# A change to a kernel

A Trainium2 kernel in raw Bass. Each change is traced through the code before it is run; then its result is given, and at the end why.

## The inputs

The reference program's inputs, by name, type and shape:

~~~text
x: float32 [8, 256, 128]
ctx_1024: float32 [8, 1601, 128]
itok_BxSx64_0_2047: int32 [8, 256, 64]
L0_xattn_Wq: float32 [128, 128]
L0_xattn_bq: float32 [128]
L0_xattn_Wkv: float32 [128, 256]
L0_xattn_bkv: float32 [256]
L0_xattn_Wo: float32 [128, 128]
L0_xattn_bo: float32 [128]
L0_ffn_w1: float32 [8, 352, 128]
L0_ffn_w2: float32 [8, 128, 352]
L0_ffn_w3: float32 [8, 352, 128]
L0_ffn_new_w1: float32 [1, 352, 128]
L0_ffn_new_w2: float32 [1, 128, 352]
L0_ffn_new_w3: float32 [1, 352, 128]
L0_ffn_gate_weight: float32 [8, 128]
L0_ffn_new_gate_weight: float32 [1, 128]
L0_ffn_gate_bias: float32 [1]
L1_xattn_W_q: float32 [128, 128]
L1_xattn_W_kv_down: float32 [128, 128]
L1_xattn_W_kv_up: float32 [256, 128]
L1_xattn_W_out: float32 [128, 128]
L1_ffn_gate_w: float32 [8, 128]
L1_ffn_w_gate: float32 [8, 128, 176]
L1_ffn_w_up: float32 [8, 128, 176]
L1_ffn_w_down: float32 [8, 176, 128]
L1_ffn_sw_gate: float32 [128, 176]
L1_ffn_sw_up: float32 [128, 176]
L1_ffn_sw_down: float32 [176, 128]
L1_ffn_shared_gate_w: float32 [1, 128]
~~~

## The kernel

This version passes the check below. Parts that the changes do not touch are left out, as marked.

~~~python
import numpy as np
import concourse.bass as bass
from concourse import mybir
from contextlib import ExitStack
P = 128
NB, NQ, D = 8, 256, 128
NS = NQ // P
NK = 1601
NK1 = 256
# ... lines 10 to 15 stand in the diff
KC1 = NK1 // P
V1 = HD + 1
QPART = (0, 1, 2, 0, 1, 0)
# ... lines 19 to 24 left out
NE = 9
# ... lines 26 to 29 left out
NEG, BIG = -1e30, 3e38
NPS = 6
NHID = 6
NCW = 5
NBANK = 7
QW, QG = 8, 4
QD = 32
TWO_ONES = float(np.array([1.0, 1.0], np.float32).view(np.uint16)[1::2].copy().view(np.float32)[0])
# ... lines 38 to 45 stand in the diff
          Wq1, Wd1, Wu1, Wout1, gw1, wg, wu, wd, swg, swu, swd, sgw, out):
    f32, bf16, i32, u32 = mybir.dt.float32, mybir.dt.bfloat16, mybir.dt.int32, mybir.dt.uint32
# ... lines 48 to 51 left out
    with ExitStack() as es:
        def sb(name, shape, dt=f32):
            return es.enter_context(nc.sbuf_tensor(name, shape, dt))
# ... lines 55 to 62 left out
        gT = [sb("gT0", [P, NE]), sb("gT1", [P, NE])]
        w1T, w3T, w2T = sb("w1T", [P, F0]), sb("w3T", [P, F0]), sb("w2T", [P, NC0, D])
# ... lines 65 to 86 stand in the diff
        kf0 = [big[:, 1280 * n:1280 * n + 512] for n in range(4)]
        kpart0 = [[big[:, 1280 * n + 512 + 256 * t:1280 * n + 768 + 256 * t].bitcast(bf16) for t in range(3)] for n in range(4)]
        kst = sb("kst", [P, NP, NK + 1], bf16)
        k1st = sb("k1st", [P, NP, NK1], bf16)
        vaug = [sb(f"vaug{k}", [P, KC, H, V1]) for k in range(2)]
        v1_all = sb("v1_all", [P, KC1 * H * V1 + QD - V1])
# ... lines 93 to 96 left out
        qst = sb("qst", [P, NS, H, SLOT], bf16)
# ... lines 98 to 101 left out
        probs = sb("probs", [P, NPS, 512])
        hid = sb("hid", [P, NHID, NQ])
        hid_all = hid[:, :, :].rearrange("p n q -> p (n q)")
        iota_i = hid_all[:, 0:P].bitcast(i32)
# ... lines 106 to 116 left out
        cntT = [sb("cntT", [P, KC1, NQ]), sq_nat[:, 0:4, :].rearrange("p a b -> p (a b)").rearrange("p (c q) -> p c q", c=KC1)]
# ... lines 118 to 131 left out
        ob = psum("ob", 512)
        acc = ob[:, NQ:2 * NQ]
        quarter = [um[:, 512 * k:512 * (k + 1)] for k in range(NBANK)]
# ... lines 135 to 141 left out
        f_psum, f_read, m_psum, u_read = (sem(n) for n in ("f_psum", "f_read", "m_psum", "u_read"))
        nm_ready, m_ready, pv_done, oT_ready, at_ready = (sem(n) for n in ("nm_ready", "m_ready", "pv_done", "oT_ready", "at_ready"))
        m1_ready, mulp, at1_ready = (sem(n) for n in ("m1_ready", "mulp", "at1_ready"))
# ... lines 145 to 161 left out
        class Steps:
            def __init__(self, eng, s):
                self.eng, self.s, self.n = eng, s, 0
            def do(self, ins):
                self.n += 1
                ins.then_inc(self.s, 1)
# ... lines 168 to 188 left out
        for c in range(0, NC0, 4):
            own = range(c, min(c + 4, NC0))
            n = rows(c, F0)
            stage("w2T", w2T[0:n, c:own[-1] + 1, :].rearrange("p c d -> p (c d)"), [w2_nat[:, k * P:k * P + n] for k in own], (w2_in, 16 * 2))
        def stage_kind(g):
# ... lines 194 to 205 stand in the diff
            return (0, u) if u < NC0 else (1, u - NC0)
        def chunk_rows(u):
            l, c = layer(u)
            return rows(c, F0) if l == 0 else P
        def owners(u):
            l, c = layer(u)
            first, last = c * P // WIDTH[l], min((c * P + P - 1) // WIDTH[l], NE - 1)
# ... lines 213 to 224 left out
        F_NEED = {"s0": 1, "s1": 1, "ctx": 1, "key": 1, "val": 1, "lat": 1, "kv1": 1, "all0": 1, "all1": 1, "w1": 1, "sta": 1, "key0": 1, "q1x": 1, "c1x": 1}
        M_NEED = {"part": 2, "pair1": 2, "xT4": 1, "pq0": 1, "mq": 1, "aT0": 1, "o0": 1, "xT1": 1, "gate0": 1, "xT2": 1, "pq1": 1,
# ... lines 227 to 232 stand in the diff
        R = Y0 + CL * NC0 + AT["turn"]
        EARLY, FIRST = int(AT["early"]), int(AT["first"])
        SIDE = int(AT["side"])
        def order():
            at = []
            def put(t, kind, b, n=0):
                at.append((t + SHIFT.get((kind, n), 0.0), len(at), kind, b, n))
            def part_at(b, k):
                own, prep = R * b, R * (b - 1)
                if b == 0:
                    return AT["b_part"] + 0.5 * k if k < FIRST else own + AT["pf"] + AT["pfs"] * (k - FIRST)
# ... lines 244 to 250 stand in the diff
                for n in range(4):
                    put(prep + AT["ctx"] + AT["ctxs"] * n, "ctx", b, n)
                    put(prep + AT["key"] + AT["keys"] * n, "key", b, n)
# ... lines 254 to 258 left out
                put(prep + Y0 + AT["lat"], "lat", b)
                for n in range(2):
                    put(prep + AT["all0"] + AT["all0s"] * n, "all0", b, n)
# ... lines 262 to 275 stand in the diff
                    put(own + 2 * AT["dfs"] * n + AT["eq"], "eq", b, n)
                    put(own + 2 * AT["dfs"] * n + AT["cnt"], "cnt", b, n)
                put(own + AT["kk1"], "key", b, 4)
# ... lines 279 to 290 left out
                    weights = own + Y1 + C1 * (tiles[NT_L1 - 1][2][0] - NC0 - AT["cl1n"]) + 0.01 * (n - NT_L1 + 1) if b < NB - 1 else 0.0
                    put(max(own + Y0 + CL * (tiles[n][2][0] - AT["cl0"]), own + XL + AT["ct0"] + 0.01 * (n - NT_L1 + 1), weights), "cl", b, n)
# ... lines 293 to 297 left out
                step = AT["pair"] if b < NB - 1 else AT["pairl"]
                first, back, chunk, each = chain + AT["pair0"], chain, chain + Y1, C1
                if b == NB - 2:
# ... lines 301 to 309 stand in the diff
                    put(chunk + each * v, "gu", b, NC0 + v)
                    put(chunk + each * v + AT["hd"], "hd", b, NC0 + v)
                    put(chunk + each * v + AT["cm"], "cm", b, NC0 + v)
                    put(chunk + each * v + AT["dk1"], "dk", b, NC0 + v)
                for n in range(NT_L1):
                    put(max(chunk + each * (tiles[n][2][0] - NC0 - AT["cl1n"]), back + AT["ct1"] + 0.01 * (n + 1)), "cl", b, n)
# ... lines 316 to 349 left out
        for kind, b in {ev[:2] for ev in EV}:
            own = [ev[2] for ev in EV if ev[:2] == (kind, b) and (kind != "part" or ev[2] % PARTS == PARTS - 1)]
            assert own == sorted(own) or kind in ("sta", "std", "cl")
        turn, users, loads = {}, {}, {}
        for kind in ("gu", "hd", "cm", "dk", "cl", "acc"):
# ... lines 355 to 359 left out
                users["cl", ev[1], tile_of[ev[2]]] = turn[ev] + 1
# ... lines 361 to 379 left out
        fill, slot, rel, place, u_free, serial = {}, {}, {}, {}, {}, {}
# ... lines 381 to 437 left out
        def _(sp):
            def load_ctx0(n):
                c0, c1 = 4 * n, min(4 * n + 4, KC - 1)
# ... lines 441 to 496 left out
            for ev in EV:
# ... lines 498 to 516 left out
                elif kind == "key0":
                    c0, w = MMAX * n, min(MMAX, NK - n * MMAX)
# ... lines 519 to 521 left out
                elif kind == "key":
                    nkey += 1
                    c0, w = (MMAX * n, min(MMAX, NK - n * MMAX)) if n < 4 else (0, NK1)
# ... lines 525 to 533 left out
                elif kind == "rel1":
# ... lines 535 to 539 left out
                    for term in range(NT):
                        src = k1_parts[KPART[term]].rearrange("(a h d) k -> h d a k", h=2, d=HD)
                        for hh in range(2):
                            r = SLOT * hh + HD * term
                            sp.dma_start(k1st[r:r + HD, :, :], src[hh]).then_inc(k1st_in, 16)
                elif kind == "rel":
                    if n == 0:
                        if b == 0:
                            sp.wait_ge(key0_out, 16 * 3 * 4)
                            sp.wait_ge(kst_one, 1)
                            sp.wait_ge(kst_half, 1)
# ... lines 551 to 557 stand in the diff
                            r = SLOT * hh + HD * term
                            sp.dma_start(kst[r:r + HD, 2 * n:2 * n + 2, 0:NK], src[hh, :, 2 * n:2 * n + 2, :]).then_inc(kst_in[n], 16)
                elif kind in ("ct0", "ct1"):
                    l = int(kind[-1])
                    sp.wait_ge(u_read, rel[ev] + 1)
                    if b >= 1:
                        sp.wait_ge(hw_ready, users["cl", b - 1, (len(tiles), NT_L1)[l] - 1])
# ... lines 565 to 579 left out
        def _(pe):
# ... lines 581 to 583 left out
            def context_T(bank, g):
                for c in range(4 * g, min(4 * g + 4, KC)):
                    kn = rows(c, NK)
# ... lines 587 to 600 left out
            def all_queries(bank, q, half):
                for k in range(8):
# ... lines 603 to 615 stand in the diff
                    pe.wait_ge(f_read, f_free[ev])
                if u_free[ev] > 0:
                    pe.wait_ge(u_read, u_free[ev])
                return quarter[place[ev][0]]
            def max_part(b, k):
# ... lines 621 to 624 left out
                if k % (4 * PARTS) == 0:
                    pe.wait_ge(f_read, fill["all0", b, p // 4] + 1)
                free_bank(("part", b, k))
                own = [quarter[q] for q in place["part", b, k]]
                n = min(KM, NK - j * KM)
                for hh in range(2):
                    o = SLOT * hh
# ... lines 632 to 665 stand in the diff
                own = [quarter[q] for q in place["pair1", b, p]]
                if p == 0:
                    pe.wait_ge(k1st_in, 16 * 2 * NT * (b + 1))
                    pe.wait_ge(u_read, rel["mq", b, 0] + 1)
                pe.wait_ge(f_read, fill["all1", b, p // 4] + 1)
                for hh in range(2):
                    pe.matmul(own[hh], identb[:, :], maskq[:, :, :].rearrange("p s k -> p (s k)"), start=True, stop=False)
                for s in range(NS):
                    for hh in range(2):
                        o = SLOT * hh
# ... lines 676 to 703 stand in the diff
                n = chunk_rows(u)
                if c == 0:
                    pe.wait_ge(u_read, rel[("xT1", "xT3")[l], b, 0] + 1)
# ... lines 707 to 714 left out
                pe.matmul(g[0:n, NQ:2 * NQ], wb, xnT[l][:, :], start=True, stop=True).then_inc(gu_ready, 1)
# ... lines 716 to 733 left out
            for ev in EV:
# ... lines 735 to 785 left out
                elif kind == "val":
                    bank = free_bank(ev)
                    pe.wait_ge(f_read, fill["ctx", b, n] + 1)
                    for c in range(4 * n, min(4 * n + 4, KC)):
                        kn = rows(c, NK)
                        m = pe.matmul(bank[0:kn, (c % 4) * P:(c % 4 + 1) * P], ctxT[:, c * P:c * P + kn], wkv_sb[:, D:2 * D], start=True, stop=True)
                    m.then_inc(f_psum, 1)
                elif kind == "lat":
# ... lines 794 to 796 left out
                    pe.matmul(bank[:, 0:NK1], wd1T[:, :], ctxT[:, 0:NK1], start=True, stop=True).then_inc(f_psum, 1)
                elif kind == "kv1":
# ... lines 799 to 801 left out
                    m.then_inc(f_psum, 1)
                elif kind == "all0":
                    bank = free_bank(ev)
                    pe.wait_ge(qst_ready, b + 1)
# ... lines 806 to 816 stand in the diff
                    pe.wait_ge(onehot_ready, NCNT * b + n + 1)
                    for q in range(QW):
                        m = pe.matmul(cnt[:, q, :], onehot[:, n % 2, q, :], idx_c[:, QW * n + q, :], start=True, stop=True)
                    m.then_inc(m_psum, 1)
                elif kind == "xT4":
                    bank = free_bank(ev)
                    pe.wait_ge(ln_ready, norm_no("n4", b))
                    halves_T(bank, lambda s: xn[:, s, :])
                    pe.wait_ge(idxf_ready, b + 1)
                    pe.transpose(bank[:, NQ:NQ + P], idx_f[:, :, :].rearrange("p s k -> p (s k)"), ident[:, :]).then_inc(m_psum, 1)
# ... lines 827 to 851 left out
                elif kind == "gate0":
# ... lines 853 to 856 left out
                    gate(bank, 0).then_inc(m_psum, 1)
                elif kind == "pq1":
# ... lines 859 to 861 left out
                    pe.wait_ge(u_read, rel["xT2", b, 0] + 1)
                    project(bank, xnT[0], wq1T[:, :]).then_inc(m_psum, 1)
                elif kind == "all1":
                    bank = free_bank(ev)
                    pe.wait_ge(qst1_ready, b + 1)
                    all_queries(bank.bitcast(bf16), qst1, n).then_inc(f_psum, 1)
                elif kind == "pair1":
# ... lines 869 to 876 stand in the diff
                    weigh1(b, n)
                elif kind in ("c1", "c1x"):
                    bank = free_bank(ev)
                    pe.wait_ge(f_read, fill["w1", b, n] + 1)
                    combine(bank, oT1).then_inc((m_psum, f_psum)[kind == "c1x"], 1)
                elif kind == "aT1":
                    bank = free_bank(ev)
                    pe.wait_ge(at1_ready, b + 1)
                    halves_T(bank, lambda s: att1[:, s, :, :].rearrange("p h d -> p (h d)")).then_inc(m_psum, 1)
# ... lines 886 to 891 left out
                elif kind == "gate1":
                    bank = free_bank(ev)
                    pe.wait_ge(u_read, rel["xT3", b, 0] + 1)
                    gate(bank, 1).then_inc(m_psum, 1)
        @block.scalar
        def _(act):
            def copy(o, i):
                return act.activation(o, i, ACT.Copy)
            act.wait_ge(pre_dve, 11)
            copy(veps[:, :, :], neg_half[:, :, :]).then_inc(act_warm, 1)
            act.wait_ge(wkv_in, 16 * 2)
            for ev in EV:
                kind, b, n = ev
                if kind in F_NEED:
                    e = fill[ev]
# ... lines 907 to 914 stand in the diff
                    own_banks = um[:, :].rearrange("p (h k) -> p h k", k=512)[0:kn, place[ev][0]:place[ev][-1] + 1, 0:w]
                    k = (2 * own) % NPS
                    act.activation(probs[0:kn, k:k + 2, 0:w], own_banks, ACT.Exp).then_inc(f_read, 1)
                elif kind == "gu":
# ... lines 919 to 922 left out
                    act.activation(hid[0:nr, own % NHID, :], quarter[place[ev][0]][0:nr, 0:NQ], ACT.Silu).then_inc(th_ready, 1)
                elif kind == "rel" and b == 0:
# ... lines 925 to 928 left out
                    for term in range(NT):
                        src = k_parts[0, KPART[term]].rearrange("(a h d) k -> h d a k", h=2, d=HD)
                        r = SLOT + HD * term
# ... lines 932 to 939 stand in the diff
                elif kind == "ctx":
                    w = min(MMAX, NK - n * MMAX)
                    copy(ctxT[:, n * MMAX:n * MMAX + w], bank[:, 0:w]).then_inc(f_read, 1)
                elif kind == "key":
# ... lines 944 to 950 left out
                    else:
                        copy(kf[:, 0:w], bank[:, 0:w]).then_inc(kf_ready, 1)
                    act.wait_ge(kf_ready, c)
# ... lines 954 to 969 stand in the diff
                    copy(dst, bank[0:height, 0:w]).then_inc(f_read, 1)
                elif kind == "key0":
                    w = min(MMAX, NK - n * MMAX)
                    act.activation(kf0[n][:, 0:w], bank[:, 0:w], ACT.Identity, bias=bk_col[:, 0:1]).then_inc(key0_f, 1)
                    act.wait_ge(key0_f, n + 1).then_inc(f_read, 1)
                    copy(kpart0[n][0][:, 0:w], kf0[n][:, 0:w]).then_inc(key0_high, 1)
                elif kind == "val":
                    nc_ = min(4, KC - 4 * n)
                    kn = rows(4 * n, NK)
                    copy(vaug[b % 2][0:kn, 4 * n:4 * n + nc_, :, 0:HD],
                         bank[0:kn, 0:nc_ * P].rearrange("p (c h d) -> p c h d", c=nc_, h=H)).then_inc(f_read, 1)
                elif kind == "lat":
                    copy(cT[:, :], bank[:, 0:NK1]).then_inc(f_read, 1)
                elif kind == "kv1":
                    copy(v1aug[:, :, :, 0:HD], bank[:, 0:NK1].rearrange("p (c h d) -> p c h d", c=KC1, h=H)).then_inc(f_read, 1)
                elif kind == "all0":
                    copy(qa[:, 4 * n:4 * n + 4, :, :].rearrange("p a s q -> p (a s q)"), bank.bitcast(bf16)).then_inc(f_read, 1)
                elif kind == "all1":
# ... lines 988 to 1002 stand in the diff
                    act.activation(le[:, :, :], lz[:, :, :], ACT.Exp).then_inc(le_ready, 1)
        @block.vector
        def _(dve):
# ... lines 1006 to 1024 left out
            def routing(l, b, st):
# ... lines 1026 to 1050 left out
                                          wtop[:, :, :].rearrange("p s t -> p (s t)").unsqueeze(2).to_broadcast([P, 2 * NS, n]), ALU.mult))
                if l == 1:
                    st.do(dve.reciprocal(cw[1][:, :, 8:9], lz[:, :, 8:9]))
# ... lines 1054 to 1060 stand in the diff
                                         in0=bank[:, 0:NQ].rearrange("p (s n) -> p s n", s=NS), scalar=SCALE,
                                         in1=bqs[:, :].unsqueeze(1).to_broadcast([P, NS, D]), op0=ALU.mult, op1=ALU.add).then_inc(u_read, 1)
                dve.wait_ge(u_read, rel["pq0", b, 0] + 1)
                st.wait()
                high_parts(qst, st).then_inc(qres_ready, 1)
            def gate_scores1(bank, st):
# ... lines 1067 to 1069 left out
                dve.tensor_tensor(lz[:, :, 0:8], g[:, :, 0:8], lneg[:, :].unsqueeze(2).to_broadcast([P, NS, 8]), ALU.add).then_inc(u_read, 1)
# ... lines 1071 to 1085 left out
            for ev in EV:
                kind, b, n = ev
                X = xs[b % 3]
                if kind in M_NEED:
                    bank = quarter[place[ev][0]]
                    pair = um[:, :].rearrange("p (h k) -> p h k", k=512)[:, place[ev][0]:place[ev][-1] + 1, :]
# ... lines 1092 to 1099 left out
                elif kind == "part":
# ... lines 1101 to 1108 left out
                    if n % PARTS == PARTS - 1:
                        dve.wait_ge(u_read, rel[ev] + 1)
                        if own >= 2:
                            dve.wait_ge(m_ready, own - 1)
                        dve.tensor_reduce(nm[:, p % 2, :, :].rearrange("p s h -> p (s h)"), mx[:, p % 2, :, :, :].rearrange("p s h j -> p (s h) j"),
                                          AX, ALU.min).then_inc(nm_ready, 1)
                elif kind == "hd":
# ... lines 1116 to 1118 left out
                    dve.tensor_tensor(h, h, g[0:nr, NQ:2 * NQ], ALU.mult).then_inc(u_read, 1)
                elif kind == "acc":
                    dve.wait_ge(dn_done, 1 + turn["dk", b, NC0 - 1 if n == 0 else NCH - 1])
                    dve.tensor_tensor(X[:, :, :], acc.rearrange("p (s d) -> p s d", s=NS), X[:, :, :], ALU.add).then_inc(acc_read, 1)
# ... lines 1123 to 1141 stand in the diff
                elif kind == "std":
                    dst = stages[n][0]
# ... lines 1144 to 1162 left out
                elif kind == "xT4":
                    if b >= 1:
                        dve.wait_ge(idxc_ready, b)
                    dve.tensor_copy(idx_t[:, :], bank[:, NQ:NQ + P]).then_inc(idxt_ready, 1)
                    dve.tensor_copy(xqT[:, :], bank[:, 0:NQ]).then_inc(u_read, 1)
# ... lines 1168 to 1180 stand in the diff
                elif kind in ("o0", "o1"):
                    if kind == "o0":
                        dve.wait_ge(xb_ready, b + 1)
                    dve.tensor_tensor(X[:, :, :], bank[:, 0:NQ].rearrange("p (s d) -> p s d", s=NS), X[:, :, :], ALU.add).then_inc(u_read, 1)
                elif kind in ("xT1", "xT2"):
                    dve.tensor_copy(xnT[0][:, :], bank[:, 0:NQ]).then_inc(u_read, 1)
                elif kind == "xT3":
                    dve.tensor_copy(xnT[1][:, :], bank[:, 0:NQ]).then_inc(u_read, 1)
# ... lines 1189 to 1204 left out
                elif kind == "msk":
                    dve.wait_ge(u_read, rel["cnt", b, NCNT - 1] + 1)
                    dve.tensor_scalar(maskT[:, :, :], cntT[b % 2][:, :, :], 0.0, NEG, ALU.is_equal, ALU.mult).then_inc(mask_ready, 1)
                elif kind == "mq":
                    dve.tensor_copy(maskq[:, :, :].rearrange("p s k -> p (s k)"), bank.bitcast(bf16)[:, 0:NS * NK1]).then_inc(u_read, 1)
                elif kind == "pq1":
# ... lines 1211 to 1213 left out
                    dve.wait_ge(u_read, rel[ev] + 1)
                    st.wait()
                    high_parts(qst1, st).then_inc(qres1_ready, 1)
# ... lines 1217 to 1224 stand in the diff
                                      AX, ALU.max, negate=True).then_inc(u_read, 1)
        @block.gpsimd
        def _(pool):
# ... lines 1228 to 1230 left out
            def next_indices(b, st):
                pool.wait_ge(idxt_ready, b + 1)
                if b >= 1:
                    pool.wait_ge(m_psum, slot["cnt", b - 1, NCNT - 1] + 1)
# ... lines 1235 to 1261 left out
            st.wait()
            pool.affine_select(out=ident[:, :], in_=ident[:, :], compare_op=ALU.not_equal, fill=1.0, base=0,
# ... lines 1264 to 1275 stand in the diff
            pool.wait_ge(pre_dve, 11)
            for ev in EV:
                kind, b, n = ev
                X = xs[b % 3]
                if kind == "part" and n % PARTS == PARTS - 1:
                    p = n // PARTS
                    pool.wait_ge(nm_ready, NP * b + p + 1)
                    max_parts(qst, nm[:, p % 2, :, :], p, m_ready, NP * b + p + 1, st)
                elif kind == "cm":
                    own, nr = turn[ev], chunk_rows(n)
                    cl = "cl", b, tile_of[n]
# ... lines 1287 to 1354 left out
~~~

## The check

Each version is built for the chip and then run in the instruction-level simulator with its race detector on. The run must end, and the outputs must be finite and agree with the reference within bounds. A version can fail by a data race, a semaphore race, a deadlock, NaN or inf, wrong values, a read of memory that it has not written, or a refusal by the build. The simulator fills memory that was never written with NaN and refuses most reads of bytes that still belong to an earlier tile.

## Change 1, to the kernel above

~~~diff
--- before.py
+++ after.py
@@ -10,6 +10,7 @@
 NIDX = 64
 H, HD = 16, 8
 NP = H // 2
+NF = H // 4
 SLOT = 64
 KC = (NK + P - 1) // P
 KLAST = NK - (KC - 1) * P
@@ -38,8 +39,8 @@
 NM = 4
 KM = (NK + NM - 1) // NM
 MMAX = 512
-AT = {'cl': 0.75, 'cl1': 0.712, 'y1': -0.194, 'y0': 0.0, 'turn': 2.741, 'early': 32, 'first': 8, 'side': 1, 'p0': 1.03, 'p0s': 1.139, 'pf': -2.842, 'pfs': 0.697, 'px': -0.045, 'pxs': 1.201, 'psn': 6.134, 'ldx': 6.705, 'ldc': 2, 'ctx': 1.722, 'ctxs': 3, 'key': 20.43, 'keys': 5.896, 'val': 1.841, 'vals': 1.977, 'rel': 46.109, 'rel3': 7.976, 'n4': 35.264, 'n4a': 37.737, 'xT4': 40.416, 'pq0': 45.686, 'idx': 53.412, 'lat': 14.631, 'all0': 50.235, 'all0s': 0.854, 'q00': -0.617, 'q0': -3.597, 'w0': 2.361, 'ev0': 1.123, 'c0': 2.45, 'dfs': 1.5, 'df': 0.6, 'eq': 3.407, 'cnt': 5.833, 'kk1': 47.116, 'kv1': 48.342, 'nm0': 2.517, 'aT0': 3.214, 'o0': 4.015, 'n1': 4.1, 'n1a': 5.081, 'xT1': 6.202, 'gate0': 6.258, 'le0': 7.981, 'rt0': 8.969, 'msk': 5.445, 'mq': 12.77, 'hd': 0.663, 'n2': 0.43, 'n2a': 1.906, 'xT2': 2.481, 'pq1': 3.678, 'all1': 6.973, 'pair0': 8.803, 'pair': 4.232, 'pairl': 1.336, 'pair1': -0.133, 'q1': 1.982, 's1': 3.149, 'mu': 3.717, 'w1': 4.923, 'c1': 6.247, 'nm1': 47.2, 'aT1': 48.3, 'o1': 48.455, 'n3': 49.3, 'n3a': 50.296, 'xT3': 51.126, 'gate1': 52.618, 'le1': 53.007, 'rt1': 53.285, 'ct0': 10.321, 'ct1': 56.388, 'cm': 1.4, 'dk0': 3.2, 'dk1': 4.2, 'cl0': 2.0, 'cl1n': 1.651, 'b_ctx': 3.028, 'b_key': 1.5, 'b_val': -37.284, 'b_n4': -49.5, 'b_n4a': -47.678, 'b_xT4': -47.547, 'b_pq0': -46.6, 'b_all0': -37.556, 'b_ldw': 2.2, 'b_ldw2': 33.683, 'b_idx': -29.495, 'b_lat': -36.0, 'b_w1': 23.127, 'b_w1s': 1.95, 'b_sq': 36.0, 'b_w2': 42.939, 'b_w2s': 1.387, 'b_part': -20.0, 'b_pre': -46.9, 'b_ldc1': -31.95, 'z_rel1': 25.333, 'z_kv1': 29.559, 'z_mq': 30.079, 'z_pair0': -6.339, 'z_pair': 3.0, 'z_back': -24.258, 'z_chunk': 0.422, 'z_each': 0.489}
-SHIFT = {('cnt', 11): -0.621, ('part', 44): 0.293, ('part', 45): 0.198, ('part', 26): -0.337, ('cnt', 14): -0.483, ('df', 28): -0.156, ('df', 7): 0.309, ('df', 8): 0.309, ('w1', 1): -0.211, ('pair1', 7): 0.319, ('part', 3): -0.1, ('part', 57): -0.306, ('key', 3): -0.019, ('cnt', 12): -0.118, ('mu', 2): -0.526, ('dk', 25): -0.13, ('eq', 6): -0.334, ('eq', 14): 0.727, ('c0', 6): 0.325}
+AT = {'cl': 0.75, 'cl1': 0.712, 'y1': -0.194, 'y0': 0.0, 'turn': 2.741, 'early': 32, 'first': 16, 'side': 1, 'p0': 1.03, 'p0s': 1.139, 'pf': -2.842, 'pfs': 0.697, 'px': -0.045, 'pxs': 0.92, 'psn': 6.134, 'ldx': 6.705, 'ldc': 2, 'ctx': 1.722, 'ctxs': 3, 'key': 20.43, 'keys': 5.896, 'val': 1.841, 'vals': 1.977, 'rel': 46.109, 'rel3': 7.976, 'n4': 35.264, 'n4a': 37.737, 'xT4': 40.416, 'pq0': 45.686, 'idx': 53.412, 'lat': 14.631, 'all0': 50.235, 'all0s': 0.854, 'q00': -0.617, 'q0': -3.597, 'w0': 2.361, 'ev0': 1.123, 'c0': 2.45, 'dfs': 1.5, 'df': 0.6, 'eq': 3.407, 'cnt': 5.833, 'kk1': 47.116, 'kv1': 48.342, 'nm0': 2.517, 'aT0': 3.214, 'o0': 4.015, 'n1': 4.1, 'n1a': 5.081, 'xT1': 6.202, 'gate0': 6.258, 'le0': 7.981, 'rt0': 8.969, 'msk': 5.445, 'mq': 12.77, 'hd': 0.663, 'n2': 0.43, 'n2a': 1.906, 'xT2': 2.481, 'pq1': 3.678, 'all1': 6.973, 'pair0': 8.803, 'pair': 4.232, 'pairl': 1.336, 'pair1': -0.133, 'q1': 1.982, 's1': 3.149, 'mu': 3.717, 'w1': 4.923, 'c1': 6.247, 'nm1': 47.2, 'aT1': 48.3, 'o1': 48.455, 'n3': 49.3, 'n3a': 50.296, 'xT3': 51.126, 'gate1': 52.618, 'le1': 53.007, 'rt1': 53.285, 'ct0': 10.321, 'ct1': 56.388, 'cm': 1.4, 'dk0': 3.2, 'dk1': 4.2, 'cl0': 2.0, 'cl1n': 1.651, 'b_ctx': 3.028, 'b_key': 1.5, 'b_val': -37.284, 'b_n4': -49.5, 'b_n4a': -47.678, 'b_xT4': -47.547, 'b_pq0': -46.6, 'b_all0': -37.556, 'b_ldw': 2.2, 'b_ldw2': 33.683, 'b_idx': -29.495, 'b_lat': -36.0, 'b_w1': 23.127, 'b_w1s': 1.95, 'b_sq': 36.0, 'b_w2': 42.939, 'b_w2s': 1.387, 'b_part': -20.0, 'b_pre': -46.9, 'b_ldc1': -31.95, 'z_rel1': 25.333, 'z_kv1': 29.559, 'z_mq': 30.079, 'z_pair0': -6.339, 'z_pair': 3.0, 'z_back': -24.258, 'z_chunk': 0.422, 'z_each': 0.489, 's1c': 0.5}
+SHIFT = {}
 def rows(c, total):
     return min(P, total - c * P)
 def build(nc, x, ctx_in, itok, Wq, bq, Wkv, bkv, Wo, bo, w1, w2, w3, nw1, nw2, nw3, gw, ngw, gb,
@@ -65,22 +66,22 @@
         wg_sb, wu_sb, wd_sb = sb("wg_sb", [P, NC1 * P]), sb("wu_sb", [P, NC1 * P]), sb("wd_sb", [P, NC1, D])
         sq_nat = sb("sq_nat", [P, 5, P])
         ident, identb = sb("ident", [P, P]), sb("identb", [P, P], bf16)
-        iota_f, iotab = sb("iota_f", [P, P]), sb("iotab", [P, P], bf16)
-        comb = sb("comb", [P, 2 * V1])
+        iota_f, iotab = sb("iota_f", [P, 16]), sb("iotab", [P, P], bf16)
+        comb = sb("comb", [P, 4 * V1])
         xs = [sb(f"x{k}", [P, NS, D]) for k in range(3)]
         xn = sb("xn", [P, NS, D])
         xnT = [sb("xnT0", [P, NQ]), sb("xnT1", [P, NQ])]
         stats, mv = sb("stats", [P, NS, 6]), sb("mv", [P, NS, 2])
         veps, rstd, neg_half = (sb(n, [P, NS, 1]) for n in ("veps", "rstd", "neg_half"))
         euler = sb("euler", [P, NS, NE])
-        big = sb("big", [P, 7456])
+        big = sb("big", [P, 7712])
         onehot = big[:, 0:1024].bitcast(bf16).rearrange("p (n q r) -> p n q r", q=QW, r=P)
         qst1 = big[:, 1024:2048].bitcast(bf16).rearrange("p (s h r) -> p s h r", s=NS, r=SLOT)
         qa1 = big[:, 2048:3072].bitcast(bf16).rearrange("p (a s q) -> p a s q", a=NP, s=NS)
         probs1 = big[:, 3072:5120].rearrange("p (n q) -> p n q", q=512)
         raw1 = big[:, 5120:5408].rearrange("p (s h v) -> p s h v", s=NS, v=V1)
-        qp = big[:, 5408:5664].bitcast(bf16).rearrange("p (n q) -> p n q", n=2)
-        qp1 = big[:, 5664:5920].bitcast(bf16).rearrange("p (n q) -> p n q", n=2)
+        qp = big[:, 5408:5920].bitcast(bf16).rearrange("p (n a q) -> p n a q", n=2, a=2)
+        qp1 = big[:, 7456:7712].bitcast(bf16).rearrange("p (a q) -> p a q", a=2)
         oT1 = big[:, 5920:6176]
         kf = big[:, 6176:6688]
         kpart = [big[:, 6688 + 256 * t:6944 + 256 * t].bitcast(bf16) for t in range(3)]
@@ -194,12 +195,10 @@
             return ("std", "sta")[g % 2]
         PARTS = NS * NM
         NH0 = NP * PARTS
-        NG = (KC + 1) // 2
-        NGB = NP * NG
+        NG = KC
+        NGB = NF * NG
         O_AT, C_AT = 1, 2
         NCNT = P // QW
-        def chunks(j):
-            return range(2 * j, min(2 * j + 2, KC))
         NCH = NC0 + NC1
         WIDTH = (I0, I1)
         def layer(u):
@@ -227,6 +226,7 @@
                   "aT1": 1, "o1": 1, "xT3": 1, "gate1": 1, "ct0": 1, "ct1": 1, "std": 1, "q0": 1, "c0": 1, "cnt": 1, "q1": 1, "c1": 1}
         SERIAL = ("key", "n4a", "n1a", "n2a", "n3a", "le0", "le1")
         XL = 56.0
+        GU = XL / NGB
         CL, C1 = AT["cl"], AT["cl1"]
         Y1 = XL + AT["y1"]
         Y0 = Y1 + C1 * NC1 + AT["y0"]
@@ -244,7 +244,7 @@
                 if k < EARLY:
                     return prep + Y1 + AT["p0"] + AT["p0s"] * (k - k % SIDE)
                 t = AT["px"] + AT["pxs"] * (k - EARLY)
-                return own + t - t % 1.0 + AT["psn"]
+                return own + GU * (t - t % 1.0) + AT["psn"]
             def order_prep(b, own, prep):
                 put(prep + AT["ldx"] if b >= 2 else AT["b_ldc1"], "ldx", b)
                 put(prep + AT["ldc"] if b >= 2 else AT["b_ldc1"], "ldc", b)
@@ -262,14 +262,14 @@
                 for k in range(NH0):
                     put(part_at(b, k), "part", b, k)
             def order_rest(b, own, chain):
-                for p in range(NP):
-                    put(own + NG * p + (AT["q00"] if p == 0 else AT["q0"]), "q0", b, p)
+                for k in range(NF):
+                    put(own + GU * NG * k + (AT["q00"] if k == 0 else AT["q0"]), "q0", b, k)
                 for g in range(NGB):
-                    put(own + g, "s0", b, g)
-                    put(own + g + AT["w0"], "w0", b, g)
-                for p in range(NP):
-                    put(own + NG * (p + 1) + AT["ev0"], "ev0", b, p)
-                    put(own + NG * (p + 1) + AT["c0"], "c0", b, p)
+                    put(own + GU * g, "s0", b, g)
+                    put(own + GU * g + AT["w0"], "w0", b, g)
+                for k in range(NF):
+                    put(own + GU * NG * (k + 1) + AT["ev0"], "ev0", b, k)
+                    put(own + GU * NG * (k + 1) + AT["c0"], "c0", b, k)
                 for n in range(P // QG):
                     put(own + AT["dfs"] * n + AT["df"], "df", b, n)
                 for n in range(NCNT):
@@ -301,9 +301,15 @@
                     step, first, back = AT["z_pair"], chain + XL + AT["z_pair0"], chain + XL + AT["z_back"]
                     chunk, each = chain + R + AT["z_chunk"], AT["z_each"]
                 for p in range(NP):
-                    for kind in ("pair1", "q1", "s1", "mu", "w1", "c1"):
-                        own_kind = kind + "x" if b == NB - 1 and kind in ("q1", "c1") else kind
-                        put(first + step * p + AT[kind], own_kind, b, p)
+                    put(first + step * p + AT["pair1"], "pair1", b, p)
+                for k in range(NF):
+                    t = first + step * (2 * k + 1)
+                    for c in range(KC1):
+                        put(t + AT["s1"] + AT["s1c"] * step * c, "s1", b, KC1 * k + c)
+                        put(t + AT["mu"] + AT["s1c"] * step * c, "mu", b, KC1 * k + c)
+                    put(t + AT["q1"], "q1x" if b == NB - 1 else "q1", b, k)
+                    put(t + AT["w1"] + AT["s1c"] * step, "w1", b, k)
+                    put(t + AT["c1"] + AT["s1c"] * step, "c1x" if b == NB - 1 else "c1", b, k)
                 for kind in ("nm1", "aT1", "o1", "n3", "n3a", "xT3", "gate1", "le1", "rt1", "ct1"):
                     put(back + AT[kind], kind, b)
                 for v in range(NC1):
@@ -551,7 +557,7 @@
                         else:
                             sp.wait_ge(kw_done, 48 * count["key", b, 3])
                     if b >= 1:
-                        sp.wait_ge(f_psum, fill["s0", b - 1, NG * (2 * n + 2) - 1] + 1)
+                        sp.wait_ge(f_psum, fill["s0", b - 1, NG * (n + 1) - 1] + 1)
                     for term in range(NT):
                         src = k_parts[b % 2, KPART[term]].rearrange("(a h d) k -> h d a k", h=2, d=HD)
                         for hh in range(1 if b == 0 else 2):
@@ -603,13 +609,15 @@
                     p, s = divmod(half * 8 + k, NS)
                     m = pe.transpose(bank[:, k * P:(k + 1) * P], q[:, s, 2 * p:2 * p + 2, :].rearrange("p h r -> p (h r)"), identb[:, :])
                 return m
-            def pair_queries(bank, q, p):
-                for s in range(NS):
-                    m = pe.transpose(bank[:, s * P:(s + 1) * P], q[:, s, 2 * p:2 * p + 2, :].rearrange("p h r -> p (h r)"), identb[:, :])
+            def four_queries(bank, q, k):
+                for a in range(2):
+                    for s in range(NS):
+                        m = pe.transpose(bank[:, a * NQ + s * P:a * NQ + (s + 1) * P],
+                                         q[:, s, 4 * k + 2 * a:4 * k + 2 * a + 2, :].rearrange("p h r -> p (h r)"), identb[:, :])
                 return m
             def combine(bank, o):
                 for s in range(NS):
-                    m = pe.matmul(bank[:, s * 2 * V1:(s + 1) * 2 * V1], o[:, s * P:(s + 1) * P], comb[:, :], start=True, stop=True)
+                    m = pe.matmul(bank[:, s * 4 * V1:(s + 1) * 4 * V1], o[:, s * P:(s + 1) * P], comb[:, :], start=True, stop=True)
                 return m
             def free_bank(ev):
                 if f_free[ev] > 0:
@@ -632,34 +640,34 @@
                     m = pe.matmul(own[hh][:, 0:n], qa[o:o + SLOT, p, s, :], kst[o:o + SLOT, p, j * KM:j * KM + n], start=True, stop=True)
                 m.then_inc(m_psum, 1)
             def scores(b, g):
-                p, j = divmod(g, NG)
-                if j == 0:
-                    pe.wait_ge(u_read, rel["q0", b, p] + 1)
+                k, c = divmod(g, NG)
+                kn = rows(c, NK)
+                if c == 0:
+                    pe.wait_ge(u_read, rel["q0", b, k] + 1)
                 free_bank(("s0", b, g))
-                own = [quarter[k] for k in place["s0", b, g]]
+                own = [quarter[q] for q in place["s0", b, g]]
                 if b == 0:
                     keep_clock(1, own[0])
-                for c in chunks(j):
-                    kn = rows(c, NK)
+                for a in range(2):
                     for hh in range(2):
                         o = SLOT * hh
-                        m = pe.matmul(own[hh][0:kn, (c % 2) * NQ:(c % 2 + 1) * NQ], kst[o:o + SLOT, p, c * P:c * P + kn],
-                                      qp[o:o + SLOT, p % 2, :], start=True, stop=True)
+                        m = pe.matmul(own[hh][0:kn, a * NQ:(a + 1) * NQ], kst[o:o + SLOT, 2 * k + a, c * P:c * P + kn],
+                                      qp[o:o + SLOT, k % 2, a, :], start=True, stop=True)
                 m.then_inc(f_psum, 1)
             def weigh(b, g):
-                p, j = divmod(g, NG)
+                k, c = divmod(g, NG)
+                kn = rows(c, NK)
                 pe.wait_ge(f_read, fill["s0", b, g] + 1)
-                if j == 0 and NP * b + p >= 1:
-                    pe.wait_ge(oT_ready, NP * b + p)
+                if c == 0 and NF * b + k >= 1:
+                    pe.wait_ge(oT_ready, NF * b + k)
                 if g == 0 and acc_before["w0", b, g] >= 1:
                     pe.wait_ge(acc_read, acc_before["w0", b, g])
-                for c in chunks(j):
-                    kn = rows(c, NK)
+                for a in range(2):
                     for hh in range(2):
-                        q = QD * (2 * hh + c % 2)
-                        m = pe.matmul(ob[q:q + V1, 0:NQ], vaug[b % 2][0:kn, c, 2 * p + hh, :],
-                                      probs[0:kn, (2 * (NGB * b + g) + hh) % NPS, (c % 2) * NQ:(c % 2 + 1) * NQ],
-                                      start=(j == 0), stop=(c + 2 >= KC), skip_group_check=True, tile_position=(0, q))
+                        q = QD * (2 * a + hh)
+                        m = pe.matmul(ob[q:q + V1, 0:NQ], vaug[b % 2][0:kn, c, 4 * k + 2 * a + hh, :],
+                                      probs[0:kn, (2 * (NGB * b + g) + hh) % NPS, a * NQ:(a + 1) * NQ],
+                                      start=(c == 0), stop=(c == KC - 1), skip_group_check=True, tile_position=(0, q))
                 m.then_inc(pv_done, 1)
             def max_pair(b, p):
                 free_bank(("pair1", b, p))
@@ -676,28 +684,31 @@
                         m = pe.matmul(own[hh][:, s * NK1:(s + 1) * NK1], qa1[o:o + SLOT, p, s, :], k1st[o:o + SLOT, p, :],
                                       start=False, stop=(s == NS - 1))
                 m.then_inc(m_psum, 1)
-            def scores1(b, p):
-                if b < NB - 1:
-                    pe.wait_ge(u_read, rel["q1", b, p] + 1)
-                else:
-                    pe.wait_ge(f_read, fill["q1x", b, p] + 1)
-                free_bank(("s1", b, p))
-                own = [quarter[k] for k in place["s1", b, p]]
-                for c in range(KC1):
+            def scores1(b, n):
+                k, c = divmod(n, KC1)
+                if c == 0:
+                    if b < NB - 1:
+                        pe.wait_ge(u_read, rel["q1", b, k] + 1)
+                    else:
+                        pe.wait_ge(f_read, fill["q1x", b, k] + 1)
+                free_bank(("s1", b, n))
+                own = [quarter[q] for q in place["s1", b, n]]
+                for a in range(2):
                     for hh in range(2):
                         o = SLOT * hh
-                        m = pe.matmul(own[hh][:, c * NQ:(c + 1) * NQ], k1st[o:o + SLOT, p, c * P:(c + 1) * P], qp1[o:o + SLOT, p % 2, :],
+                        m = pe.matmul(own[hh][:, a * NQ:(a + 1) * NQ], k1st[o:o + SLOT, 2 * k + a, c * P:(c + 1) * P], qp1[o:o + SLOT, a, :],
                                       start=True, stop=True)
                 m.then_inc(f_psum, 1)
-            def weigh1(b, p):
-                bank = free_bank(("w1", b, p))
-                pe.wait_ge(mulp, NP * b + p + 1)
+            def weigh1(b, k):
+                bank = free_bank(("w1", b, k))
                 for c in range(KC1):
-                    for hh in range(2):
-                        q = QD * (2 * hh + c)
-                        v = c * H * V1 + (2 * p + hh) * V1
-                        m = pe.matmul(bank[q:q + QD, 0:NQ], v1_all[:, v:v + QD], probs1[:, (2 * p + hh) % 4, c * NQ:(c + 1) * NQ],
-                                      start=True, stop=True, tile_position=(0, q))
+                    pe.wait_ge(mulp, NP * b + KC1 * k + c + 1)
+                    for a in range(2):
+                        for hh in range(2):
+                            q = QD * (2 * a + hh)
+                            v = c * H * V1 + (4 * k + 2 * a + hh) * V1
+                            m = pe.matmul(bank[q:q + QD, 0:NQ], v1_all[:, v:v + QD], probs1[:, (2 * (KC1 * k + c) + hh) % 4, a * NQ:(a + 1) * NQ],
+                                          start=(c == 0), stop=(c == KC1 - 1), skip_group_check=True, tile_position=(0, q))
                 m.then_inc(f_psum, 1)
             def gate_up(b, u):
                 l, c = layer(u)
@@ -806,11 +817,11 @@
                     all_queries(bank.bitcast(bf16), qst, n).then_inc(f_psum, 1)
                 elif kind == "q0":
                     bank = free_bank(ev)
-                    pe.wait_ge(m_ready, NP * b + n + 1)
-                    pair_queries(bank.bitcast(bf16), qst, n).then_inc(m_psum, 1)
+                    pe.wait_ge(m_ready, NP * b + 2 * n + 2)
+                    four_queries(bank.bitcast(bf16), qst, n).then_inc(m_psum, 1)
                 elif kind == "c0":
                     bank = free_bank(ev)
-                    pe.wait_ge(oT_ready, NP * b + n + 1)
+                    pe.wait_ge(oT_ready, NF * b + n + 1)
                     combine(bank, oT).then_inc(m_psum, 1)
                 elif kind == "cnt":
                     cnt = free_bank(ev)[:, 0:QW * NS * KC1].rearrange("p (q n) -> p q n", n=NS * KC1)
@@ -869,8 +880,8 @@
                     max_pair(b, n)
                 elif kind in ("q1", "q1x"):
                     bank = free_bank(ev)
-                    pe.wait_ge(m1_ready, NP * b + n + 1)
-                    pair_queries(bank.bitcast(bf16), qst1, n).then_inc((m_psum, f_psum)[kind == "q1x"], 1)
+                    pe.wait_ge(m1_ready, NP * b + 2 * n + 2)
+                    four_queries(bank.bitcast(bf16), qst1, n).then_inc((m_psum, f_psum)[kind == "q1x"], 1)
                 elif kind == "s1":
                     scores1(b, n)
                 elif kind == "w1":
@@ -907,8 +918,7 @@
                     bank = quarter[place[ev][0]]
                     act.wait_ge(f_psum, e + 1)
                 if kind == "s0":
-                    p, j = divmod(n, NG)
-                    kn, w = rows(2 * j, NK), NQ * len(chunks(j))
+                    kn, w = rows(n % NG, NK), 2 * NQ
                     own = NGB * b + n
                     if own >= 3:
                         act.wait_ge(pv_done, own - 2)
@@ -932,8 +942,8 @@
                         act.dma_start(kst[r:r + HD, 2 * n:2 * n + 2, 0:NK], src[1, :, 2 * n:2 * n + 2, :]).then_inc(kst_in[n], 16)
                 elif kind == "ev0":
                     act.wait_ge(pv_done, NGB * b + NG * (n + 1))
-                    if NP * b + n >= 1:
-                        act.wait_ge(m_psum, slot["c0", b - (n == 0), (n - 1) % NP] + 1)
+                    if NF * b + n >= 1:
+                        act.wait_ge(m_psum, slot["c0", b - (n == 0), (n - 1) % NF] + 1)
                     if n == 0 and b >= 1:
                         act.wait_ge(cw_out, 16 * count["ct0", b - 1, 0])
                     copy(oT[:, :], ob[:, 0:NQ]).then_inc(oT_ready, 1)
@@ -954,16 +964,13 @@
                     copy(kpart[0][:, 0:w], kf[:, 0:w]).then_inc(kp0_ready, 1)
                     act.wait_ge(kp0_ready, c).then_inc(f_read, 1)
                 elif kind == "q1x":
-                    if n >= 2:
-                        act.wait_ge(f_psum, fill["s1", b, n - 2] + 1)
-                    else:
-                        act.wait_ge(f_psum, fill["s1", b - 1, NP - 2 + n] + 1)
-                    copy(qp1[:, n % 2, :], bank.bitcast(bf16)[:, 0:NQ]).then_inc(f_read, 1)
+                    act.wait_ge(f_psum, fill["s1", b - (n == 0), (KC1 * n - 1) % NP] + 1)
+                    copy(qp1[:, :, :].rearrange("p a q -> p (a q)"), bank.bitcast(bf16)[:, 0:2 * NQ]).then_inc(f_read, 1)
                 elif kind == "c1x":
                     if n == 0:
                         act.wait_ge(at1_ready, b)
-                    copy(raw1[:, :, 2 * n:2 * n + 2, :].rearrange("p s h d -> p s (h d)"),
-                         bank[:, 0:NS * 2 * V1].rearrange("p (s n) -> p s n", s=NS)).then_inc(f_read, 1)
+                    copy(raw1[:, :, 4 * n:4 * n + 4, :].rearrange("p s h d -> p s (h d)"),
+                         bank[:, 0:NS * 4 * V1].rearrange("p (s n) -> p s n", s=NS)).then_inc(f_read, 1)
                 elif kind == "sta":
                     dst = stages[n][0]
                     height, w = dst.shape
@@ -988,15 +995,15 @@
                     copy(qa1[:, 4 * n:4 * n + 4, :, :].rearrange("p a s q -> p (a s q)"), bank.bitcast(bf16)).then_inc(f_read, 1)
                 elif kind == "s1":
                     if n >= 2:
-                        act.wait_ge(f_psum, fill["w1", b, n - 2] + 1)
+                        act.wait_ge(f_psum, fill["w1", b, n // KC1 - 1] + 1)
                     k = (2 * n) % 4
                     own_banks = um[:, :].rearrange("p (h k) -> p h k", k=512)[:, place[ev][0]:place[ev][-1] + 1, :]
                     act.activation(probs1[:, k:k + 2, :], own_banks, ACT.Exp).then_inc(f_read, 1)
                 elif kind == "w1":
                     if b == NB - 1 and n >= 1:
                         act.wait_ge(f_psum, fill["c1x", b, n - 1] + 1)
-                    elif NP * b + n >= 1:
-                        act.wait_ge(m_psum, slot["c1", b - (n == 0), (n - 1) % NP] + 1)
+                    elif NF * b + n >= 1:
+                        act.wait_ge(m_psum, slot["c1", b - (n == 0), (n - 1) % NF] + 1)
                     copy(oT1, bank[:, 0:NQ]).then_inc(f_read, 1)
                 elif kind == "le1":
                     act.wait_ge(lz_ready, count[ev])
@@ -1054,7 +1061,7 @@
                 st.link(dve.tensor_tensor(cw[l][:, :, 0:n], pick[:, :, 0, 0:n], pick[:, :, 1, 0:n], ALU.add))
             def queries0(bank, b, st):
                 if b >= 1:
-                    dve.wait_ge(m_psum, slot["q0", b - 1, NP - 1] + 1)
+                    dve.wait_ge(m_psum, slot["q0", b - 1, NF - 1] + 1)
                     dve.wait_ge(qst_ready, b)
                 st.do(dve.memset(qst[:, :, :, KROWS:MROWS], 0.0))
                 dve.scalar_tensor_tensor(out=qs[:, :, :, :].rearrange("p s h d -> p s (h d)"),
@@ -1123,19 +1130,19 @@
                 elif kind in ("ct0", "ct1"):
                     dve.tensor_copy(cwT[int(kind[-1])], bank[0:NE, 0:NQ]).then_inc(u_read, 1)
                 elif kind == "q0":
-                    if NP * b + n >= 2:
-                        dve.wait_ge(f_psum, fill["s0", b - (n < 2), NG * ((n - 2) % NP) + NG - 1] + 1)
-                    dve.tensor_copy(qp[:, n % 2, :], bank.bitcast(bf16)[:, 0:NQ]).then_inc(u_read, 1)
+                    if NF * b + n >= 2:
+                        dve.wait_ge(f_psum, fill["s0", b - (n < 2), NG * ((n - 2) % NF) + NG - 1] + 1)
+                    dve.tensor_copy(qp[:, n % 2, :, :].rearrange("p a q -> p (a q)"), bank.bitcast(bf16)[:, 0:2 * NQ]).then_inc(u_read, 1)
                 elif kind == "q1":
-                    if NP * b + n >= 2:
-                        dve.wait_ge(f_psum, fill["s1", b - (n < 2), (n - 2) % NP] + 1)
-                    dve.tensor_copy(qp1[:, n % 2, :], bank.bitcast(bf16)[:, 0:NQ]).then_inc(u_read, 1)
+                    if NF * b + n >= 1:
+                        dve.wait_ge(f_psum, fill["s1", b - (n == 0), (KC1 * n - 1) % NP] + 1)
+                    dve.tensor_copy(qp1[:, :, :].rearrange("p a q -> p (a q)"), bank.bitcast(bf16)[:, 0:2 * NQ]).then_inc(u_read, 1)
                 elif kind in ("c0", "c1"):
                     r = (raw, raw1)[kind == "c1"]
                     if n == 0 and b >= 1:
                         dve.wait_ge((at_ready, at1_ready)[kind == "c1"], b)
-                    dve.tensor_copy(r[:, :, 2 * n:2 * n + 2, :].rearrange("p s h d -> p s (h d)"),
-                                    bank[:, 0:NS * 2 * V1].rearrange("p (s n) -> p s n", s=NS)).then_inc(u_read, 1)
+                    dve.tensor_copy(r[:, :, 4 * n:4 * n + 4, :].rearrange("p s h d -> p s (h d)"),
+                                    bank[:, 0:NS * 4 * V1].rearrange("p (s n) -> p s n", s=NS)).then_inc(u_read, 1)
                 elif kind == "cnt":
                     dve.tensor_copy(cntT[b % 2].rearrange("p c (s q) -> p q s c", s=NS)[:, QW * n:QW * (n + 1), :, :],
                                     bank[:, 0:QW * NS * KC1].rearrange("p (q s c) -> p q s c", s=NS, c=KC1)).then_inc(u_read, 1)
@@ -1168,13 +1175,13 @@
                 elif kind == "pq0":
                     queries0(bank, b, st)
                 elif kind == "nm0":
-                    dve.wait_ge(u_read, rel["c0", b, NP - 1] + 1)
+                    dve.wait_ge(u_read, rel["c0", b, NF - 1] + 1)
                     normalise(raw, att, rec, st).then_inc(at_ready, 1)
                 elif kind == "nm1":
                     if b < NB - 1:
-                        dve.wait_ge(u_read, rel["c1", b, NP - 1] + 1)
+                        dve.wait_ge(u_read, rel["c1", b, NF - 1] + 1)
                     else:
-                        dve.wait_ge(f_read, fill["c1x", b, NP - 1] + 1)
+                        dve.wait_ge(f_read, fill["c1x", b, NF - 1] + 1)
                     normalise(raw1, att1, rec1, st).then_inc(at1_ready, 1)
                 elif kind in ("aT0", "aT1"):
                     dve.tensor_copy(attT[:, :], bank[:, 0:NQ]).then_inc(u_read, 1)
@@ -1217,8 +1224,8 @@
                 elif kind == "mu":
                     k = (2 * n) % 4
                     dve.wait_ge(f_read, fill["s1", b, n] + 1)
-                    dve.scalar_tensor_tensor(out=probs1[:, k:k + 2, :], in0=probs1[:, k:k + 2, :], scalar=BIG,
-                                             in1=cntT[b % 2].rearrange("p c q -> p (c q)").unsqueeze(1).to_broadcast([P, 2, 512]),
+                    own = probs1[:, k:k + 2, :].rearrange("p h (a q) -> p (h a) q", q=NQ)
+                    dve.scalar_tensor_tensor(out=own, in0=own, scalar=BIG, in1=cntT[b % 2][:, n % KC1, :].unsqueeze(1).to_broadcast([P, 4, NQ]),
                                              op0=ALU.min, op1=ALU.mult).then_inc(mulp, 1)
                 elif kind == "pair1":
                     dve.tensor_reduce(mx1[:, n, :, :], pair.rearrange("p h (s k) -> p h s k", k=NK1),
@@ -1264,12 +1271,12 @@
                                pattern=[[-1, P]], channel_multiplier=1).then_inc(const_ready, 1)
             pool.affine_select(out=identb[:, :], in_=identb[:, :], compare_op=ALU.not_equal, fill=1.0, base=0,
                                pattern=[[-1, P]], channel_multiplier=1).then_inc(const_ready, 1)
-            st.do(pool.tensor_copy(iota_f[:, :], iota_i[:, :]))
+            st.do(pool.tensor_copy(iota_f[:, :], iota_i[:, 0:16]))
             st.do(pool.tensor_copy(iotab[:, :], iota_i[:, :]))
             st.do(pool.memset(idx_c[:, :, :], 0.0))
             st.link(pool.memset(comb[:, :], 0.0))
             for t in range(4):
-                part = comb[QD * t:QD * (t + 1), V1 * (t // 2):V1 * (t // 2 + 1)]
+                part = comb[QD * t:QD * (t + 1), V1 * t:V1 * (t + 1)]
                 st.link(pool.affine_select(out=part, in_=part, compare_op=ALU.not_equal, fill=1.0, base=0,
                                            pattern=[[-1, V1]], channel_multiplier=1))
             pool.memset(kst[:, 0:2, :].rearrange("p a k -> p (a k)").bitcast(f32), TWO_ONES).then_inc(kst_one, 1)
~~~

### Trace

1. The diff in order.
- `NF = H // 4` = 4 is added. `AT` changes `first` to 16 and `pxs` to 0.92 and gains `s1c`; `SHIFT` is emptied.
- `iota_f` shrinks to 16 columns, `comb` grows to 36, and `big` grows to 7712. `qp` becomes `[P,2,2,256]`; `qp1` becomes `[P,2,256]` at 7456:7712.
- `NG` = 13 and `NGB` = 52; `chunks` goes. `GU` = 56/52 scales the event times.
- `q0`, `ev0`, `c0`, `q1`, `w1` and `c1` run per four heads. `s1` and `mu` run per (four heads, chunk).
- The `rel` wait, PE helpers, activation waits, vector waits and `comb` fill follow.

2. Constants. KC = ceil(1601/128) = 13 and KLAST = 65. The old NG was 7, with 56 score groups; now there are 4·13 = 52. GU·52 = 56 = XL, so the last `c0` stays at own+58.45.

3. Buffers. `qp` spans 512 fp32 = 1024 bf16 = 2·2·256, inside 5408:5920, where the old `qp` and `qp1` lay. `qp1` spans 256 fp32 = 512 bf16. `kpart` ends at 6688+768 = 7456, where `qp1` begins. The last `kpart0` ends at 5120, below `qp`. Net growth is 1024+72−448 = 648 bytes per partition; the total cannot be formed from the printed lines. `iota_f` is filled from `iota_i[:, 0:16]`; its readers are in omitted lines.

4. Scores. For g=0, k=0, c=0: `kst[o:o+SLOT, a, 0:128]` meets `qp[o:o+SLOT, 0, a, :]` and fills `own[hh][:, a*256...]`. For g=25: k=1, c=12, kn=65, pairs 2 and 3. For g=51: k=3, pairs 6 and 7. Do two row tiles share a PSUM bank? `hh` selects both the row half and the bank, so each bank sees one row tile. The second `start=True` in a bank clears bits, not data, by the Trainium skill's PSUM page. The exponential reads `[0:kn]`, width 512, all written by the four matmuls.

5. `probs` has six slots, two per group. Group `own` waits `pv_done >= own-2`, so group own-3 has been consumed. Group 3 waits for 1. Closed.

6. `weigh`. Quadrant q = 32(2a+hh) holds head 4k+2a+hh and accumulates thirteen chunks, with `start=(c == 0)`. Does one start wipe another open group? The four groups lie in different 32-partition quadrants, and the Trainium skill's PSUM page makes the zero region bank × quadrant. The next k starts after `oT_ready >= NF*b+k`; k=1 waits for 1. The `acc` half shares the bank. Its accumulation is scheduled after the block's scores, and `acc_before` still guards g=0.

7. Combination. `comb` rows 32t to 32t+8 map to columns 9t to 9t+8, so quadrant t gives head 4k+t. `bank[:, 0:72]` copies into `raw[:, :, 4n:4n+4, :]`, with 36 columns per s. Four n cover 16 heads. `ev0` waits `pv_done` 13, 26, 39, 52 in block 0 and `c0` of the preceding step.

8. Query reuse. `q0` writes slot n%2 and waits for the final score of n-2: block 1, n=0 uses block 0, group 13·2+12 = 38; n=1 uses 51. `q0` waits `m_ready` NP·b+2n+2, so both pairs have their maxima. The next `qst` write waits for `slot["q0", b-1, NF-1]`. The `rel` load n waits score 13(n+1)−1: 12, 25, 38, 51, exactly the four-head unit reading pairs 2n and 2n+1.

9. Can `q0` stand before its own `part` events on the tensor queue? In block 0, parts 0–15 lie at −20 to −12.5. Part 31 is at −2.842+0.697·15 = 7.6, before `q0`(1) at 14−3.597 = 10.4. Part 47 is at 18.8 before 24.4, and part 63 at 29.9 before 38.4. In later blocks part 47 is at 14.0+6.134 = 20.1 and part 63 at 30.15+6.134 = 36.3, each before its `q0`. Part 31 comes from the preparation formula: prep+55.806+1.03+35.309 = own+33.6−0.75·NC0−0.712·NC1. It must be below own+10.4, so the subtracted sum must exceed 23.2. NC0 and NC1 stand in omitted lines, so this margin stays unconfirmed. The old `SHIFT` key `('dk', 28)` implies at least 29 chunks, a sum of at least about 20.6.

10. Layer 1. Does single-buffered `qp1` get overwritten? The copy for n waits score `(KC1*n-1)%NP`: n=0 uses the preceding block's 7, n=1 uses 1, n=3 uses 5. `q1x` has the same wait, so scalar also follows vector's last write through PE. With step 1.336 (the printed `pairl`), score 2k+1 is at t+3.817 and the next `q1` at t+2.672+1.982 = t+4.654, so the score is issued first. With 4.232 the gap is larger.

11. `probs1`: event n fills slots (2n)%4 and the next. n≥2 waits `w1` n//2−1: n=2 and 3 wait 0, n=7 waits 2. `w1`(k) reads (2(2k+c)+hh)%4 after `mulp` NP·b+2k+c+1, matching one `mu` per event. At step 1.336, `w1`(k) is at t+5.591 and the next `s1` at t+5.821, so no cycle forms. For n<2 in a later block, scalar has already passed the `f_psum` waits of the preceding block's `w1` copies, which stand earlier in its queue.

12. `mu` views two slots as `[P,4,256]` and broadcasts `cntT[b % 2][:, n % KC1, :]`; n%2 is the chunk. The values match the old per-chunk multiplier.

13. `weigh1` accumulates two chunks into one 32-row quadrant. The last v is 144+135 = 279, and 279+32 = 311, exactly the width of `v1_all`. All 32 rows are written, so `oT1` is full. `oT1` reuse waits for `c1` or `c1x` n−1; block 7's n=0 waits block 6's `c1` 3.

14. `four_queries` writes 512 bf16 = 1 KiB, inside one bank, by aligned 128-column transposes. Each copy takes `0:2*NQ`, all of it. `m1_ready` NP·b+2n+2 covers both pairs; `pair1` p=2k+1 is at t−0.133, before `q1` at t+1.982.

15. `ev0` at +1.123 precedes the last `w0` at −1.077+2.361 = +1.284 in the list. They sit on different queues; the last score's exponential is at −1.077, ahead of `ev0`, so `w0` can proceed. The next quadrant start is at +2.361. Nothing in the printed lines closes a cycle.

16. Weighing. Indices, slots and counts agree at first, middle and last trips. The riskiest new access is the single `qp1`, closed by the wait on `fill["s1", b - (n == 0), (KC1 * n - 1) % NP] + 1`. What remains is the unprinted part-31 margin and space, neither shown to fail. The forecast is a pass, with deadlock as the main alternative.

Verdict before the run: it passes the check (chance of passing: 73 in 100).

### Result

The version passed the check.

## Why change 1 passed

A near version deadlocked:

~~~text
DeadlockException: Deadlock detected!
simulate(): machine quiescent with 29 timeline(s) still parked — deadlock:
  core 0 I-14607: parked on SemWait { wait: SyncWait { sync_type: semaphore, id: 114, ant_name: Some("f_psum"), wait_mode: sem_ge_imm, wait_value: Some(153), wait_reg: None }, receive_overhead_ns: 4 }
  core 0 I-17895: parked on SemWait { wait: SyncWait { sync_type: semaphore, id: 116, ant_name: Some("m_psum"), wait_mode: sem_ge_imm, wait_value: Some(208), wait_reg: None }, receive_overhead_ns: 11 }
[cut]
~~~

From that version to this one:

~~~diff
--- before.py
+++ after.py
@@ -40,5 +40,5 @@
 KM = (NK + NM - 1) // NM
 MMAX = 512
-AT = {'cl': 0.75, 'cl1': 0.712, 'y1': -0.194, 'y0': 0.0, 'turn': 2.741, 'early': 32, 'first': 16, 'side': 1, 'p0': 1.03, 'p0s': 1.139, 'pf': -2.842, 'pfs': 0.697, 'px': -0.045, 'pxs': 1.0, 'psn': 6.134, 'ldx': 6.705, 'ldc': 2, 'ctx': 1.722, 'ctxs': 3, 'key': 20.43, 'keys': 5.896, 'val': 1.841, 'vals': 1.977, 'rel': 46.109, 'rel3': 7.976, 'n4': 35.264, 'n4a': 37.737, 'xT4': 40.416, 'pq0': 45.686, 'idx': 53.412, 'lat': 14.631, 'all0': 50.235, 'all0s': 0.854, 'q00': -0.617, 'q0': -3.597, 'w0': 2.361, 'ev0': 1.123, 'c0': 2.45, 'dfs': 1.5, 'df': 0.6, 'eq': 3.407, 'cnt': 5.833, 'kk1': 47.116, 'kv1': 48.342, 'nm0': 2.517, 'aT0': 3.214, 'o0': 4.015, 'n1': 4.1, 'n1a': 5.081, 'xT1': 6.202, 'gate0': 6.258, 'le0': 7.981, 'rt0': 8.969, 'msk': 5.445, 'mq': 12.77, 'hd': 0.663, 'n2': 0.43, 'n2a': 1.906, 'xT2': 2.481, 'pq1': 3.678, 'all1': 6.973, 'pair0': 8.803, 'pair': 4.232, 'pairl': 1.336, 'pair1': -0.133, 'q1': 1.982, 's1': 3.149, 'mu': 3.717, 'w1': 4.923, 'c1': 6.247, 'nm1': 47.2, 'aT1': 48.3, 'o1': 48.455, 'n3': 49.3, 'n3a': 50.296, 'xT3': 51.126, 'gate1': 52.618, 'le1': 53.007, 'rt1': 53.285, 'ct0': 10.321, 'ct1': 56.388, 'cm': 1.4, 'dk0': 3.2, 'dk1': 4.2, 'cl0': 2.0, 'cl1n': 1.651, 'b_ctx': 3.028, 'b_key': 1.5, 'b_val': -37.284, 'b_n4': -49.5, 'b_n4a': -47.678, 'b_xT4': -47.547, 'b_pq0': -46.6, 'b_all0': -37.556, 'b_ldw': 2.2, 'b_ldw2': 33.683, 'b_idx': -29.495, 'b_lat': -36.0, 'b_w1': 23.127, 'b_w1s': 1.95, 'b_sq': 36.0, 'b_w2': 42.939, 'b_w2s': 1.387, 'b_part': -20.0, 'b_pre': -46.9, 'b_ldc1': -31.95, 'z_rel1': 25.333, 'z_kv1': 29.559, 'z_mq': 30.079, 'z_pair0': -6.339, 'z_pair': 3.0, 'z_back': -24.258, 'z_chunk': 0.422, 'z_each': 0.489, 's1c': 0.5}
+AT = {'cl': 0.75, 'cl1': 0.712, 'y1': -0.194, 'y0': 0.0, 'turn': 2.741, 'early': 32, 'first': 16, 'side': 1, 'p0': 1.03, 'p0s': 1.139, 'pf': -2.842, 'pfs': 0.697, 'px': -0.045, 'pxs': 0.92, 'psn': 6.134, 'ldx': 6.705, 'ldc': 2, 'ctx': 1.722, 'ctxs': 3, 'key': 20.43, 'keys': 5.896, 'val': 1.841, 'vals': 1.977, 'rel': 46.109, 'rel3': 7.976, 'n4': 35.264, 'n4a': 37.737, 'xT4': 40.416, 'pq0': 45.686, 'idx': 53.412, 'lat': 14.631, 'all0': 50.235, 'all0s': 0.854, 'q00': -0.617, 'q0': -3.597, 'w0': 2.361, 'ev0': 1.123, 'c0': 2.45, 'dfs': 1.5, 'df': 0.6, 'eq': 3.407, 'cnt': 5.833, 'kk1': 47.116, 'kv1': 48.342, 'nm0': 2.517, 'aT0': 3.214, 'o0': 4.015, 'n1': 4.1, 'n1a': 5.081, 'xT1': 6.202, 'gate0': 6.258, 'le0': 7.981, 'rt0': 8.969, 'msk': 5.445, 'mq': 12.77, 'hd': 0.663, 'n2': 0.43, 'n2a': 1.906, 'xT2': 2.481, 'pq1': 3.678, 'all1': 6.973, 'pair0': 8.803, 'pair': 4.232, 'pairl': 1.336, 'pair1': -0.133, 'q1': 1.982, 's1': 3.149, 'mu': 3.717, 'w1': 4.923, 'c1': 6.247, 'nm1': 47.2, 'aT1': 48.3, 'o1': 48.455, 'n3': 49.3, 'n3a': 50.296, 'xT3': 51.126, 'gate1': 52.618, 'le1': 53.007, 'rt1': 53.285, 'ct0': 10.321, 'ct1': 56.388, 'cm': 1.4, 'dk0': 3.2, 'dk1': 4.2, 'cl0': 2.0, 'cl1n': 1.651, 'b_ctx': 3.028, 'b_key': 1.5, 'b_val': -37.284, 'b_n4': -49.5, 'b_n4a': -47.678, 'b_xT4': -47.547, 'b_pq0': -46.6, 'b_all0': -37.556, 'b_ldw': 2.2, 'b_ldw2': 33.683, 'b_idx': -29.495, 'b_lat': -36.0, 'b_w1': 23.127, 'b_w1s': 1.95, 'b_sq': 36.0, 'b_w2': 42.939, 'b_w2s': 1.387, 'b_part': -20.0, 'b_pre': -46.9, 'b_ldc1': -31.95, 'z_rel1': 25.333, 'z_kv1': 29.559, 'z_mq': 30.079, 'z_pair0': -6.339, 'z_pair': 3.0, 'z_back': -24.258, 'z_chunk': 0.422, 'z_each': 0.489, 's1c': 0.5}
 SHIFT = {}
 def rows(c, total):
~~~

The easiest break is query order on the tensor queue. `q0` now waits `NP * b + 2 * n + 2`, so `q0` 3 needs the maxima of the last pair, which need part 63. Part 63 must therefore be listed before `q0` 3.

For b of at least 1 and k of at least `EARLY` (32), `part_at` gives `own + GU * (t - t % 1.0) + AT["psn"]`, with GU = 56/52. `q0` 3 stands at own + 42 − 3.597 = own + 38.403.

- Passing version, `pxs` 0.92: t = 28.475, floor 28, so part 63 is at own + 36.288, which is 2.115 earlier.
- Near version, `pxs` 1.0: t = 30.955, floor 30, so part 63 is at own + 38.442, which is 0.039 later. Part 62, at own + 37.365, was still in time.

In the near version the tensor queue reaches `q0` 3 first and waits for a maximum whose matmul lies behind it. The parked `m_psum` wait for 208 is likely the vector engine's wait for `q0` 3; the `f_psum` wait for 153 is likely scalar starved behind it. The message names no pair. The two versions differ only in `pxs`.

The rule comes from the code: one queue issues in list order, so a wait must not depend on a later entry. Block 0 uses `pf` and is unaffected: its part 63 is at 29.917.

On a chip. No chip run of this version is shown, and a pass in the simulator leaves that open.

The trace in hindsight. Step 9 decided it: it put part 63 at 36.3 before `q0` at 38.4, as recounted (36.288 and 38.403). Step 16 instead named the single `qp1` as riskiest; its wait does hold.

Step 9 has a false number: "The old `SHIFT` key `('dk', 28)` implies at least 29 chunks". The printed keys are `('dk', 25)` and `('df', 28)`, so at least 26 chunks, and a sum of at least 26 · 0.712 = 18.5, not 20.6.

Its part-31 doubt rested on left-out NC0 and NC1; the pass settles that no deadlock follows there. The space total in step 3 and the accumulation order in step 6 also leaned on left-out lines, and the pass settles both for the checker.

To carry over. When a change makes one queue event wait for twice as many earlier events and rescales the event times, recompute the list position of the last producer against each waiting consumer, floor and scale included, for both the first block and later blocks.
